# A change to a kernel

A Trainium2 kernel in Tile. Each change is traced through the code before it is run; then its result is given, and at the end why.

## The inputs

From the reference program:

~~~python
kernel_name = 'mk_xattn_ffn_d2_seqx_r8_188b6d'
~~~

The reference program's inputs, by name, type and shape:

~~~text
x: float32 [4, 256, 256]
itok_BxS_13_99985: int32 [4, 256]
ctx_2048: float32 [4, 256, 256]
L0_ffn_Wq: float32 [256, 256]
L0_ffn_Wk: float32 [256, 256]
L0_ffn_Wv: float32 [256, 256]
L0_ffn_Wo: float32 [256, 256]
L0_ffn_w_ln1: float32 [256]
L0_ffn_w_ln2: float32 [256]
L0_ffn_Wr: float32 [8, 256]
L0_ffn_Wg: float32 [8, 512, 256]
L0_ffn_Wu: float32 [8, 512, 256]
L0_ffn_Wd: float32 [8, 256, 512]
L1_xattn_w: float32 [256]
L1_xattn_u: float32 [256]
L1_ffn_w1: float32 [1024, 256]
L1_ffn_w2: float32 [256, 1024]
~~~

## The kernel

This version passes the check below. Parts that the changes do not touch are left out, as marked.

~~~python
from contextlib import ExitStack
import concourse.bass as bass
import concourse.tile as tile
from concourse import mybir
from concourse.ap import dram_disjoint_views
from concourse.masks import make_identity
from concourse._compat import with_exitstack
F32 = mybir.dt.float32
F32R = mybir.dt.float32r
BF16 = mybir.dt.bfloat16
I32 = mybir.dt.int32
U32 = mybir.dt.uint32
AF = mybir.ActivationFunctionType
ALU = mybir.AluOpType
AX = mybir.AxisListType
P = 128
D = 256
NT = 8
NB = 4
NH = 16
NE = 8
CAP = 320
FULL = CAP
NSLOT = NE * CAP
NTOK = NT * P
XW = 260
MAGIC = 12582912.0
NEG = -1.0e30
ROFF = bass.IndirectOffsetOnAxis
LN_EXP = "natural_log_exp_and_others"
def interleave(*jobs):
    live = [[g, n, 0] for g, n in jobs]
    while live:
        j = min(live, key=lambda s: (s[2] + 0.5) / s[1])
        try:
            next(j[0])
            j[2] += 1
        except StopIteration:
            live.remove(j)
@with_exitstack
def kernel_body(ctx, tc, x, tok, ctxT, wqkvT, woS, w_ln1, w_ln2, wrT, wguT, wdT, dec_w, dec_u,
                      w1T, w2T, out, dbg=None):
    nc = tc.nc
    V, A, G, T, S = nc.vector, nc.scalar, nc.gpsimd, nc.tensor, nc.sync
    const = ctx.enter_context(tc.tile_pool(name="const", bufs=1))
    keep = ctx.enter_context(tc.tile_pool(name="keep", bufs=1))
    sm = ctx.enter_context(tc.tile_pool(name="sm", bufs=2))
    ps = ctx.enter_context(tc.tile_pool(name="ps", bufs=2, space=bass.MemoryType.PSUM))
    dram = ctx.enter_context(tc.tile_pool(name="dram", bufs=1, space=bass.MemoryType.DRAM))
    p_s1 = tc.tile_pool(name="p_s1", bufs=2, side="right")
    s1 = p_s1.__enter__()
    count = [0]
    PSB = {"S": 3, "X": 2, "M": 2, "O": 1}
    def psum(tag, shape, dt=F32):
        count[0] += 1
        return ps.tile(shape, dt, tag=tag, name=f"ps{tag}{count[0]}", bufs=PSB[tag])
    def small(tag, shape, dt=F32, bufs=None):
        count[0] += 1
        return sm.tile(shape, dt, tag=tag, name=f"{tag}_{count[0]}", bufs=bufs)
    def dump(name, ap, sel=None):
        if dbg is not None and name in dbg:
            S.dma_start(dbg[name] if sel is None else dbg[name][:, sel], ap)
    x1 = keep.tile([P, NT, D], F32, name="x1")
    ctx_sb = keep.tile([P, 4, 2, D], F32, name="ctx_sb")
    ctx_hi = s1.tile([P, 4, 2, D], F32R, name="ctx_hi", bufs=1)
    ctx_lo = s1.tile([P, 4, 2, D], F32R, name="ctx_lo", bufs=1)
    tok_i = const.tile([P, NT], I32, name="tok_i")
    def load_x(b):
        S.dma_start(x1[:, 2 * b:2 * b + 2, :], x[256 * b:256 * b + 256, :].rearrange("(t p) d -> p t d", p=P))
    def load_ctx(e):
        A.dma_start(ctx_sb[:, e], ctxT[e].rearrange("(c p) i -> p c i", p=P))
    load_x(0)
    load_ctx(0)
    load_x(1)
    load_ctx(1)
    A.dma_start(tok_i, tok.rearrange("(t p) -> p t", p=P))
    load_ctx(2)
    load_x(2)
    load_ctx(3)
    load_x(3)
    mhalf = const.tile([P, 2], F32, name="mhalf")
    V.memset(mhalf, -0.5)
    ident = const.tile([P, P], F32, name="ident")
    make_identity(nc, ident)
    ident_h = const.tile([P, P], BF16, name="ident_h")
    ones_h = const.tile([P, P], BF16, name="ones_h")
    tri_h = const.tile([P, P], BF16, name="tri_h")
    mask_h = const.tile([P, 4, P], BF16, name="mask_h")
    mask2_h = const.tile([P, 2, 256], BF16, name="mask2_h")
    iota8 = const.tile([P, NE], F32, name="iota8")
    dumpi = const.tile([P, NB, 2, 2], F32, name="dumpi")
    ones_w = const.tile([P, D], F32, name="ones_w")
    ones_f = ones_w[:, :P]
    zeros = const.tile([P, XW], F32, name="zeros")
    wr_sb = const.tile([P, 2, NE], F32, name="wr_sb")
    ln1_c = const.tile([P, 2, 1], F32, name="ln1_c")
    ln2_c = const.tile([P, 2, 1], F32, name="ln2_c")
    dwu = const.tile([P, 2, 2], F32, name="dwu")
    wB = const.tile([P, 2, 256], F32, name="wB")
    magic = const.tile([P, 1], F32, name="magic")
    XS = dram.tile([NSLOT + 2 * NTOK, XW], F32, name="XS")
    YS = dram.tile([NSLOT, D], F32, name="YS")
    XF = dram.tile([NTOK, D], F32, name="XF")
    XR = dram.tile([NTOK, D], F32, name="XR")
    XSv = dram_disjoint_views(XS, 16)
    def constants():
# ... lines 107 to 111 left out
        G.affine_select(out=tri_h, in_=ones_h, pattern=[[1, P]], base=0, channel_multiplier=-1,
                        compare_op=ALU.is_gt, fill=0.0)
        V.memset(mask_h, 0.0)
        G.affine_select(out=mask_h, in_=mask_h, pattern=[[0, 4], [-1, P]], base=0, channel_multiplier=1,
                        compare_op=ALU.is_ge, fill=NEG)
        V.memset(mask2_h, 0.0)
        G.affine_select(out=mask2_h, in_=mask2_h, pattern=[[0, 2], [-1, 256]], base=P, channel_multiplier=1,
                        compare_op=ALU.is_ge, fill=NEG)
        G.iota(iota8, pattern=[[1, NE]], base=0, channel_multiplier=0, allow_small_or_imprecise_dtypes=True)
        G.iota(dumpi, pattern=[[256, NB], [1024, 2], [P, 2]], base=NSLOT, channel_multiplier=1,
               allow_small_or_imprecise_dtypes=True)
        A.dma_start(ln1_c[:, :, 0], w_ln1.rearrange("(c p) -> p c", p=P))
        A.dma_start(ln2_c[:, :, 0], w_ln2.rearrange("(c p) -> p c", p=P))
        A.dma_start(wr_sb, wrT.rearrange("(c p) f -> p c f", p=P))
        A.dma_start(dwu[:, :, 0], dec_w.rearrange("(c p) -> p c", p=P))
        A.dma_start(dwu[:, :, 1], dec_u.rearrange("(c p) -> p c", p=P))
    def zero_slots():
        S.dma_start(XS[:NSLOT].rearrange("(c p) d -> p c d", p=P), zeros[:, None, :].to_broadcast([P, NSLOT // P, XW]))
    def mm3(o, lhi, llo, rhi, rlo, start, stop):
        T.matmul(o, lhsT=lhi, rhs=rlo, start=start, stop=False)
        T.matmul(o, lhsT=llo, rhs=rhi, start=False, stop=False)
        T.matmul(o, lhsT=lhi, rhs=rhi, start=False, stop=stop)
    def stats(key, aps):
        n = len(aps)
        st = small("st" + key, [P, n, 6])
        mv = small("mv" + key, [P, n, 2])
        for i, a in enumerate(aps):
            V.bn_stats(st[:, i], a)
        for i, a in enumerate(aps):
            V.bn_aggr(mv[:, i], st[:, i])
        return mv
    def rsq(key, ms):
        n = ms.shape[1]
        ve = small("ve" + key, [P, n])
        V.tensor_scalar(ve, ms, 1e-5, None, ALU.add)
        r = small("rs" + key, [P, n])
        G.tensor_tensor(r, ve, mhalf[:, :n], ALU.pow)
        return r
    def neg_bias(key, mv, r):
        nb = small("nb" + key, [P, mv.shape[1], 1])
        V.scalar_tensor_tensor(nb, mv[:, :, 0:1], -1.0, r[:, :, None], ALU.mult, ALU.mult)
        return nb
    def layernorm(key, aps, outs, on_act=False):
        mv = stats(key, aps)
        r = rsq(key, mv[:, :, 1])
        if on_act:
            nb = neg_bias(key, mv, r)
        for i, (a, o) in enumerate(zip(aps, outs)):
            if on_act:
                A.activation(o, a, AF.Identity, bias=nb[:, i], scale=r[:, i:i + 1])
            else:
                V.tensor_scalar(o, a, mv[:, i, 0:1], r[:, i:i + 1], ALU.subtract, ALU.mult)
    def recip_neg(pool, d, nm):
        r0 = pool.tile([P, 2, 256], F32, tag="r0", name=f"r0{nm}")
        A.activation(r0, d, AF.Ln)
        A.activation(r0, r0, AF.Exp, scale=-1.0)
        V.tensor_tensor(d, d, r0, ALU.mult)
        V.scalar_tensor_tensor(d, d, -2.0, r0, ALU.add, ALU.mult)
        return d
    def transpose2(tag, tiles):
        pt = psum(tag, [P, 2, 2, P])
        for c in range(2):
            for i in range(2):
                T.transpose(pt[:, c, i], tiles[i][:, c * P:(c + 1) * P], ident)
        return pt.rearrange("p c i n -> p c (i n)")
    def split_act(hi, lo, src, scale=None):
        if scale is None:
            A.copy(hi, src)
            V.tensor_tensor(lo, src, hi.bitcast(F32), ALU.subtract)
        else:
            A.activation(hi, src, AF.Copy, scale=scale)
            V.scalar_tensor_tensor(lo, src, scale, hi.bitcast(F32), ALU.mult, ALU.subtract)
    emask = const.tile([P, 4, NT], F32, name="emask")
    xnT_hi = s1.tile([P, 2, NTOK], F32R, name="xnT_hi", bufs=1)
    xnT_lo = s1.tile([P, 2, NTOK], F32R, name="xnT_lo", bufs=1)
    def first_mask():
        tokf = const.tile([P, NT], F32, name="tokf")
        V.tensor_copy(tokf, tok_i)
        ge = const.tile([P, 3, NT], F32, name="ge")
        for k in range(3):
            V.tensor_scalar(ge[:, k], tokf, 3125.0 * (k + 1), None, ALU.is_ge)
        V.tensor_scalar(emask[:, 0], ge[:, 0], -1.0, 1.0, ALU.mult, ALU.add)
        V.tensor_tensor(emask[:, 1:3], ge[:, 0:2], ge[:, 1:3], ALU.subtract)
        V.tensor_copy(emask[:, 3], ge[:, 2])
    def first_norm(b):
        xn = [s1.tile([P, D], F32, tag=f"xn{i}", name=f"xn{b}_{i}", bufs=1) for i in range(2)]
        layernorm("a", [x1[:, 2 * b + i] for i in range(2)], xn)
        pt = transpose2("M", xn)
        bs = slice(256 * b, 256 * b + 256)
        split_act(xnT_hi[:, :, bs], xnT_lo[:, :, bs], pt)
    def ctx_split(e):
        A.copy(ctx_hi[:, e], ctx_sb[:, e])
        G.tensor_tensor(ctx_lo[:, e], ctx_sb[:, e], ctx_hi[:, e].bitcast(F32), ALU.subtract)
    def first_up(n, e, m, g):
        ns = slice(512 * n, 512 * n + 512)
        ph = psum("S", [P, 512])
        for k in range(2):
            mm3(ph, ctx_hi[:, e, k, m * P:(m + 1) * P], ctx_lo[:, e, k, m * P:(m + 1) * P],
                xnT_hi[:, k, ns], xnT_lo[:, k, ns], k == 0, k == 1)
        sil = s1.tile([P, 512], F32, tag="sil", name=f"sil{n}{e}{m}")
        A.activation(sil, ph, AF.Silu)
        V.tensor_tensor(sil, ph, sil, ALU.mult)
        A.copy(g[0][:, m], sil)
        V.tensor_tensor(g[1][:, m], sil, g[0][:, m].bitcast(F32), ALU.subtract)
    def first_down(n, e, tp, g):
        py = psum("X", [P, 2, D])
        for i in range(2):
            tt = 2 * tp + i
            for k in range(2):
                mm3(py[:, i], g[0][:, k, tt * P:(tt + 1) * P], g[1][:, k, tt * P:(tt + 1) * P],
                    ctx_hi[:, e, k], ctx_lo[:, e, k], k == 0, k == 1)
        for i in range(2):
            t = 4 * n + 2 * tp + i
            V.scalar_tensor_tensor(x1[:, t], py[:, i], emask[:, e, t:t + 1], x1[:, t], ALU.mult, ALU.add)
    def first_half(n):
        prev = None
        for e in range(4):
            g = [s1.tile([P, 2, 512], F32R, tag=f"g{j}", name=f"g{j}{n}{e}") for j in range(2)]
            for m in range(2):
                first_up(n, e, m, g)
                yield
                if prev is not None:
                    first_down(n, e - 1, m, prev)
                    yield
            prev = g
        for m in range(2):
            first_down(n, 3, m, prev)
            yield
    p_at = tc.tile_pool(name="p_at", bufs=2)
    at = p_at.__enter__()
    wqkv_hi = at.tile([P, 2, 3 * D], F32R, name="wqkv_hi", bufs=1)
    wqkv_lo = at.tile([P, 2, 3 * D], F32R, name="wqkv_lo", bufs=1)
    wo_sb = at.tile([P, 4, D], F32, name="wo_sb", bufs=1)
    vs = [at.tile([P, 2, NH, 32], F32, name=f"vs{i}", bufs=1) for i in range(2)]
    QK = [at.tile([P, 2, 8, 256], F32R, name=f"QK{i}", bufs=1) for i in range(2)]
    DQK = [dram.tile([2, 2, 66, 2048], F32, name=f"DQK{i}") for i in range(2)]
    DMX = [dram.tile([32, 256], F32, name=f"DMX{i}") for i in range(2)]
    Msum = keep.tile([P, NT, NE], BF16, name="Msum")
    route = keep.tile([P, NT, 4], F32, name="route")
    posi = keep.tile([P, NB, 2, 2], I32, name="posi")
    posg = keep.tile([P, NB, 2, 2], I32, name="posg")
    xins, xTs, ons = {}, {}, {}
    def att_weights():
        src = wqkvT.rearrange("(c p) f -> p c f", p=P)
        G.dma_start(wqkv_hi, src)
        for c in range(2):
            wqraw = at.tile([P, 4 * D], F32, tag="On", name=f"wqraw{c}", bufs=1)[:, :3 * D]
            A.dma_start(wqraw, src[:, c])
            G.tensor_tensor(wqkv_lo[:, c], wqraw, wqkv_hi[:, c].bitcast(F32), ALU.subtract)
        A.dma_start(wo_sb, woS.rearrange("(c p) f -> p c f", p=P))
        for i in range(2):
            G.memset(vs[i], 1.0)
            for a, w in ((0, zeros[:, :D]), (1, ones_w)):
                S.dma_start(DQK[i][a, 0, 48:64].rearrange("d (a n) -> (d a) n", a=8), w)
                S.dma_start(DQK[i][a, 0, 64:66].rearrange("d (a n) -> (d a) n", a=8), w[:16])
                S.dma_start(DQK[i][a, 1, 48:62].rearrange("d (a n) -> (d a) n", a=8), w[:112])
    def att_in(b):
        tl = [2 * b, 2 * b + 1]
        dqk = DQK[b % 2]
        xts = [x1[:, t] for t in tl]
        mv = stats("b", xts)
        r = rsq("b", mv[:, :, 1])
        ms = small("msb", [P, 2])
        V.tensor_tensor(ms, r, r, ALU.mult)
        V.tensor_tensor(ms, ms, mv[:, :, 1], ALU.mult)
        r1 = rsq("b1", ms)
        nb = neg_bias("b", mv, r)
        rr = small("rrb", [P, 2])
        V.tensor_tensor(rr, r, r1, ALU.mult)
        yield
        xr = [at.tile([P, D], F32, tag=f"xr{i}", name=f"xr{b}_{i}", bufs=1) for i in range(2)]
        for i in range(2):
            V.tensor_scalar(xr[i], xts[i], mv[:, i, 0:1], rr[:, i:i + 1], ALU.subtract, ALU.mult)
        xin = at.tile([P, 2, D], F32, tag="xin", name=f"xin{b}", bufs=3)
        xins[b] = xin
        for i in range(2):
            A.activation(xin[:, i], xts[i], AF.Identity, bias=nb[:, i], scale=r[:, i:i + 1])
        pt = transpose2("M", xr)
        xT_hi = at.tile([P, 2, 256], F32R, tag="xT_hi", name=f"xThi{b}", bufs=1)
        xT_lo = at.tile([P, 2, 256], F32R, tag="xT_lo", name=f"xTlo{b}", bufs=1)
        for c in range(2):
            split_act(xT_hi[:, c], xT_lo[:, c], pt[:, c], ln1_c[:, c])
        yield
        for j, nm in enumerate("qk"):
            pq = psum("M", [P, 2, 256])
            for hg in range(2):
                cs = slice(j * D + hg * P, j * D + (hg + 1) * P)
                for k in range(2):
                    mm3(pq[:, hg], wqkv_hi[:, k, cs], wqkv_lo[:, k, cs], xT_hi[:, k], xT_lo[:, k], k == 0, k == 1)
            qh = at.tile([P, 2, 256], F32R, tag="qh", name=f"{nm}h{b}")
            ql = at.tile([P, 2, 256], F32R, tag="ql", name=f"{nm}l{b}")
            split_act(qh, ql, pq)
            parts = (qh, ql, qh) if nm == "q" else (qh, qh, ql)
            for r_, part in enumerate(parts):
                S.dma_start(dqk[j, :, 16 * r_:16 * r_ + 16].rearrange("r d (t n) -> r (d t) n", t=4),
                            part.bitcast(F32).rearrange("p g n -> p (g n)"))
            yield
        xTs[b] = (xT_hi, xT_lo)
    def att_load(b):
        vsb, QKb, dqk = vs[b % 2], QK[b % 2], DQK[b % 2]
        xT_hi, xT_lo = xTs[b]
        G.dma_start(QKb, dqk.rearrange("a r d (t n) -> (r d) a t n", t=8)[:P])
        pv = psum("M", [P, 2, 256])
        for i in range(2):
            for k in range(2):
                mm3(pv[:, i], xT_hi[:, k, i * P:(i + 1) * P], xT_lo[:, k, i * P:(i + 1) * P],
                    wqkv_hi[:, k, 2 * D:], wqkv_lo[:, k, 2 * D:], k == 0, k == 1)
        A.copy(vsb[:, :, :, :16], pv.rearrange("p i (h d) -> p i h d", h=NH))
        yield
    ROWS1 = (slice(0, 48), slice(64, 114))
    ROWS2 = (slice(0, 64), slice(64, 114))
    def att_max(b):
        QKb = QK[b % 2]
        mx = small("mx", [P, 2, 2, 8])
        for q, n in ((0, 4), (1, 2)):
            mask = mask_h if q == 0 else mask2_h
            for g in range(8 // n):
                pp = [psum("X", [P, n, P * (q + 1)]) for _ in range(2)]
                for par in range(2):
                    T.matmul(pp[par], lhsT=ident_h, rhs=mask, start=True, stop=False)
                for tt in range(n):
                    for par in range(2):
                        t = n * g + tt
                        T.matmul(pp[par][:, tt], lhsT=QKb[ROWS1[par], 0, t, q * P:(q + 1) * P],
                                 rhs=QKb[ROWS1[par], 1, t, :P * (q + 1)], start=False, stop=(tt == n - 1))
                for par in range(2):
                    V.reduce_max(mx[:, q, par, n * g:n * g + n], pp[par], AX.X)
                yield
        mh = small("mh", [P, 4, 2, 8], F32R)
        mxv = mx.rearrange("p q r t -> p (q r) t")
        V.tensor_scalar(mh[:, :, 0], mxv, -1.0, None, ALU.mult)
        V.scalar_tensor_tensor(mh[:, :, 1], mxv, -1.0, mh[:, :, 0].bitcast(F32), ALU.mult, ALU.subtract)
        pm = psum("M", [P, 256])
        for q in range(2):
            T.transpose(pm[:32, q * P:(q + 1) * P],
                        mh[:, 2 * q:2 * q + 2].rearrange("p r a t -> p (r a t)").bitcast(F32), ident)
        mT = small("mT", [32, 256])
        A.copy(mT, pm[:32])
        S.dma_start(DMX[b % 2], mT)
        G.dma_start(QKb[62:66, 0], DMX[b % 2].rearrange("(a t) n -> a t n", t=8))
        yield
    def att_mix(b):
        vsb, QKb = vs[b % 2], QK[b % 2]
        Pt0 = at.tile([P, NH, 256], F32, tag="Pt0", name=f"Pt0_{b}", bufs=1)
        Pt1 = at.tile([P, NH, P], F32, tag="Pt1", name=f"Pt1_{b}", bufs=1)
        On = at.tile([P, 4, 256], F32, tag="On", name=f"On{b}", bufs=1)
        ons[b] = On
        def scores(k, g, n):
            pp = [psum("S", [P, n, P * (2 - k)]) for _ in range(2)]
            for tt in range(n):
                for par in range(2):
                    t = n * g + tt
                    T.matmul(pp[par][:, tt], lhsT=QKb[ROWS2[par], 1, t, k * P:(k + 1) * P],
                             rhs=QKb[ROWS2[par], 0, t, k * P:], start=True, stop=True)
            for par in range(2):
                o = (Pt1 if k else Pt0)[:, 2 * n * g + par:2 * n * (g + 1):2]
                A.activation(o, pp[par], AF.Exp, scale=0.25)
                d = o[:, :, :P]
                G.affine_select(out=d, in_=d, pattern=[[0, n], [1, P]], base=0,
                                channel_multiplier=-1, compare_op=ALU.is_ge, fill=0.0)
        for g2 in range(2):
            scores(1, g2, 4)
            yield
            scores(0, 2 * g2, 2)
            yield
            scores(0, 2 * g2 + 1, 2)
            yield
            po = psum("O", [P, 2, 256])
            for gg in range(2):
                h0 = 8 * g2 + 4 * gg
                for v, pr, lo, st, sp in ((0, Pt0[:, :, :P], 0, True, True), (0, Pt0[:, :, P:], P, True, False),
                                          (1, Pt1, P, False, True)):
                    for j in range(4):
                        T.matmul(po[32 * j:32 * j + 32, gg, lo:lo + P], lhsT=vsb[:, v, h0 + j], rhs=pr[:, h0 + j],
                                 start=st, stop=sp, tile_position=(0, 32 * j))
            L = at.tile([P, 2, 256], F32, tag="L", name=f"L{b}{g2}")
            V.stream_shuffle(L, po, mask=[16] * 32)
            nrc = recip_neg(at, L, f"L{b}{g2}")
            V.scalar_tensor_tensor(On[:, 2 * g2:2 * g2 + 2], po, -1.0, nrc, ALU.mult, ALU.mult)
            yield
    def att_out(b):
        tl = [2 * b, 2 * b + 1]
        On = ons[b]
        xa = at.tile([P, 2, D], F32, tag="xa", name=f"xa{b}")
        pw = psum("M", [P, 2, D])
        for i in range(2):
            for g in range(4):
# ... lines 399 to 401 left out
        S.dma_start(XR[256 * b:256 * b + 256].rearrange("(t p) d -> p t d", p=P), x1[:, 2 * b:2 * b + 2])
        dump("xa", xa, slice(2 * b, 2 * b + 2))
        yield
        mv2 = stats("c", [xa[:, i] for i in range(2)])
        ms2 = small("msc", [P, 2])
        V.tensor_tensor(ms2, mv2[:, :, 0], mv2[:, :, 0], ALU.mult)
        V.tensor_tensor(ms2, ms2, mv2[:, :, 1], ALU.add)
        r2 = rsq("c", ms2)
        xf = at.tile([P, 2, XW], F32, tag="xf", name=f"xf{b}")
# ... lines 411 to 413 left out
        xfT = at.tile([P, 2, 256], F32, tag="xfT", name=f"xfT{b}", bufs=1)
        pt = transpose2("M", [xf[:, i] for i in range(2)])
        for c in range(2):
            A.activation(xfT[:, c], pt[:, c], AF.Copy, scale=ln2_c[:, c])
        yield
        pr = psum("M", [P, 2, NE])
        for i in range(2):
            for k in range(2):
# ... lines 422 to 431 left out
        M = small("M", [P, 2, 2, NE])
# ... lines 433 to 436 left out
        prk = psum("M", [P, 2, NE])
# ... lines 438 to 452 left out
        V.tensor_copy(xf[:, :, D + 2:D + 3], rt[:, :, 2:3])
        V.memset(xf[:, :, D + 3:], 0.0)
        yield
        for k in range(2):
# ... lines 457 to 470 left out
        for i in range(2):
            for k in range(2):
                G.indirect_dma_start(out=XSv[4 * b + 2 * k + i],
                                     out_offset=ROFF(ap=posi[:, b, k, i:i + 1], axis=0),
                                     in_=xf[:, i], in_offset=None)
        yield
    TS = [(0, P), (P, P), (2 * P, CAP - 2 * P)]
    wts = {}
    def exp_weights_up(e):
        wg_hi = wp.tile([P, 2, 1024], F32R, tag="wg_hi", name=f"wghi{e}")
        wg_lo = wp.tile([P, 2, 1024], F32R, tag="wg_lo", name=f"wglo{e}")
        sg = wguT[e].rearrange("(c p) f -> p c f", p=P)
        G.dma_start(wg_hi, sg)
        for c in range(2):
            wraw = wp.tile([P, 1024], F32, tag="wraw", name=f"wraw{e}{c}", bufs=1)
            S.dma_start(wraw, sg[:, c])
            G.tensor_tensor(wg_lo[:, c], wraw, wg_hi[:, c].bitcast(F32), ALU.subtract)
        wts[e] = (wg_hi, wg_lo)
    def exp_weights_down(e):
        wd_hi = wp.tile([P, 4, D], F32R, tag="wd_hi", name=f"wdhi{e}")
        wd_lo = wp.tile([P, 4, D], F32R, tag="wd_lo", name=f"wdlo{e}")
        sd = wdT[e].rearrange("(c p) f -> p c f", p=P)
        G.dma_start(wd_hi, sd)
        wraw = wp.tile([P, 1024], F32, tag="wraw", name=f"wraw{e}d", bufs=1).rearrange("p (c f) -> p c f", c=4)
        S.dma_start(wraw, sd)
        G.tensor_tensor(wd_lo, wraw, wd_hi.bitcast(F32), ALU.subtract)
        wts[e] += (wd_hi, wd_lo)
    xes = {}
    def exp_load(e):
        xs = mo.tile([P, 3, XW], F32, tag="xs", name=f"xs{e}", bufs=3)
        S.dma_start(xs[:, 0:2], XS[e * CAP:e * CAP + 256].rearrange("(c p) d -> p c d", p=P))
        S.dma_start(xs[:CAP - 256, 2], XS[e * CAP + 256:e * CAP + CAP])
        xes[e] = (xs,)
    def exp_in(e):
        xs = xes[e][0]
        pe = small("pe", [P, 3, 1], bufs=3)
        for lo, hi, n in ((0, 2, P), (2, 3, CAP - 256)):
            V.tensor_scalar(pe[:n, lo:hi], xs[:n, lo:hi, D + 2:D + 3], float(e), None, ALU.is_equal)
            V.tensor_tensor(pe[:n, lo:hi], pe[:n, lo:hi], xs[:n, lo:hi, D + 1:D + 2], ALU.mult)
            V.tensor_tensor(pe[:n, lo:hi], pe[:n, lo:hi], xs[:n, lo:hi, D:D + 1], ALU.add)
        xe_hi = mo.tile([P, 2, CAP], F32R, tag="xe_hi", name=f"xehi{e}")
        xe_lo = mo.tile([P, 2, CAP], F32R, tag="xe_lo", name=f"xelo{e}")
        for c in range(2):
            pt = psum("M", [P, CAP])
            for i, (o, n) in enumerate(TS):
                T.transpose(pt[:, o:o + n], xs[:n, i, c * P:(c + 1) * P], ident[:n, :n])
            split_act(xe_hi[:, c], xe_lo[:, c], pt, ln2_c[:, c])
        xes[e] = (xe_hi, xe_lo, pe)
    def exp_up(e, m, a):
        wg_hi, wg_lo = wts[e][:2]
        xe_hi, xe_lo, _ = xes[e]
# ... lines 522 to 526 left out
        sl = mo.tile([P, CAP], F32, tag="sl", name=f"sl{e}{m}")
        A.activation(sl, pgu[0], AF.Silu)
        ac = mo.tile([P, CAP], F32, tag="ac", name=f"ac{e}{m}")
# ... lines 530 to 532 left out
    def exp_down(e, i, a, ye):
        wd_hi, wd_lo = wts[e][2:]
        o, n = TS[i]
        py = psum("O" if i == 1 else "M", [P, D])
        for k in range(4):
            mm3(py[:n], a[0][:, k, o:o + n], a[1][:, k, o:o + n], wd_hi[:, k], wd_lo[:, k], k == 0, k == 3)
        A.activation(ye[:n, i], py[:n], AF.Copy, scale=xes[e][2][:n, i])
    def exp_store(e, ye):
        S.dma_start(YS[e * CAP:e * CAP + 256].rearrange("(c p) d -> p c d", p=P), ye[:, 0:2])
        S.dma_start(YS[e * CAP + 256:e * CAP + CAP], ye[:CAP - 256, 2])
# ... lines 543 to 551 left out
    interleave((first_half(0), 16))
    zero_slots()
    for b in range(2, NB):
        first_norm(b)
    def chain(*gens):
        for g in gens:
            yield from g
    interleave((first_half(1), 16), (chain(att_in(0), att_load(0), att_max(0), att_in(1)), 17))
    p_s1.__exit__(None, None, None)
    wp = ctx.enter_context(tc.tile_pool(name="wp", bufs=2, side="right"))
    for c in range(2):
        G.tensor_copy(wB[:, c], dwu[:, c, 0:1].to_broadcast([P, 256]))
    tc.keep_in_program_order(A.preload_act_table_set(LN_EXP))
    interleave((att_mix(0), 8), (chain(att_load(1), att_max(1)), 8), (att_in(2), 4))
    exp_weights_up(0)
    exp_weights_down(0)
    interleave((att_mix(1), 8), (chain(att_load(2), att_max(2)), 8), (att_in(3), 4), (att_out(0), 4))
    exp_weights_up(1)
    exp_weights_down(1)
    interleave((att_mix(2), 8), (chain(att_load(3), att_max(3)), 8), (att_out(1), 4))
    interleave((att_mix(3), 8), (att_out(2), 4))
    interleave((att_out(3), 4))
    p_at.__exit__(None, None, None)
    pc = psum("M", [P, NE])
    for t in range(NT):
        T.matmul(pc, lhsT=ones_h, rhs=Msum[:, t], start=(t == 0), stop=(t == NT - 1))
    most = const.tile([P, 2], F32, name="most")
    V.reduce_max(most[:, 0:1], pc, AX.X)
    most_i = const.tile([P, 1], I32, name="most_i")
    V.tensor_copy(most_i, most[:, 0:1])
    keep2 = ctx.enter_context(tc.tile_pool(name="keep2", bufs=1))
    p_mo = tc.tile_pool(name="p_mo", bufs=2)
# ... lines 584 to 586 left out
    exp_in(0)
    prev = None
    for e in range(NE):
        a = [mo.tile([P, 4, CAP], F32R, tag=f"a{j}", name=f"a{j}{e}") for j in range(2)]
# ... lines 591 to 598 left out
        if e + 3 < NE:
            exp_load(e + 3)
        if e + 2 < NE:
            exp_weights_up(e + 2)
            if e > 0:
                exp_weights_down(e + 1)
        elif e + 1 < NE:
            exp_weights_down(e + 1)
        prev = (a, mo.tile([P, 3, D], F32, tag="ye", name=f"ye{e}"))
# ... lines 608 to 610 left out
    def quant_w(nm, wT, nch, width):
        raw = mo.tile([P, nch, width], F32, tag="wq_raw", name=f"{nm}_raw", bufs=1)
        S.dma_start(raw, wT.rearrange("(c p) f -> p c f", p=P))
        wq = keep2.tile([P, nch, width], BF16, name=f"{nm}_q")
        s1_ = small("s1", [P, 1])
        V.tensor_reduce(s1_, raw, AX.XY, ALU.add, apply_absolute_value=True)
        pz = psum("M", [P, 1])
        T.matmul(pz, lhsT=ones_f, rhs=s1_, start=True, stop=True)
        sc = const.tile([P, 2], F32, name=f"{nm}_sc")
        V.tensor_scalar(sc[:, 0:1], pz, 1.0 / (nch * P * width), 1e-5, ALU.mult, ALU.max)
        V.reciprocal(sc[:, 1:2], sc[:, 0:1])
        V.tensor_scalar(raw, raw, sc[:, 1:2], 1.0, ALU.mult, ALU.min)
        V.tensor_scalar(raw, raw, -1.0, MAGIC, ALU.max, ALU.add)
        V.tensor_scalar(wq, raw, -MAGIC, None, ALU.add)
        return wq, sc
    w1q, sc1 = quant_w("w1", w1T, 2, 1024)
    w2q, sc2 = quant_w("w2", w2T, 8, D)
    p_mo.__exit__(None, None, None)
    p_tl = tc.tile_pool(name="p_tl", bufs=2)
    tl_ = p_tl.__enter__()
    def gather(b):
        for k in range(2):
            for i in range(2):
                G.indirect_dma_start(out=x1[:, 2 * b + i], out_offset=None, in_=YS,
                                     in_offset=ROFF(ap=posg[:, b, k, i:i + 1], axis=0), compute_op=ALU.add)
        dump("x2", x1[:, 2 * b:2 * b + 2], slice(2 * b, 2 * b + 2))
    def wkv(b):
        x2 = [x1[:, 2 * b + i] for i in range(2)]
        kk = [tl_.tile([P, D], F32, tag=f"kk{i}", name=f"kk{b}_{i}") for i in range(2)]
        layernorm("d", x2, kk, on_act=True)
        kT = tl_.tile([P, 2, 256], F32, tag="kT", name=f"kT{b}")
        A.copy(kT, transpose2("S", kk))
        yield
        oo = tl_.tile([P, 2, 257], F32, tag="oo", name=f"oo{b}")
# ... lines 645 to 647 left out
        dl = tl_.tile([P, 2, 256], F32, tag="dl", name=f"dl{b}")
        V.tensor_tensor(dl, kT, oo[:, :, :256], ALU.subtract)
        z = tl_.tile([P, 4, 2, 256], F32, tag="z", name=f"z{b}")
        ew = tl_.tile([P, 4, 2, 256], F32, tag="ew", name=f"ew{b}")
# ... lines 652 to 659 left out
        ev2 = tl_.tile([P, 2, 256], F32, tag="ev2", name=f"ev2{b}")
        G.tensor_tensor(ev2, e2, vb, ALU.mult)
        ev1 = tl_.tile([P, 2, 256], F32, tag="ev1", name=f"ev1{b}")
        G.tensor_tensor(ev1, e1, vb, ALU.mult)
        pq = tl_.tile([P, 2, 2, 257], F32, tag="pq", name=f"pq{b}")
        G.memset(pq[:, :, :, 0:1], 0.0)
        nu = tl_.tile([P, 2, 256], F32, tag="nu", name=f"nu{b}")
        de = tl_.tile([P, 2, 256], F32, tag="de", name=f"de{b}")
# ... lines 668 to 684 left out
        yield
    def act_scale(key, zt, bufs):
        am = small("am" + key, [P, 4], bufs=bufs)
        V.tensor_reduce(am[:, 0:1], zt, AX.X, ALU.max, apply_absolute_value=True)
        V.tensor_scalar(am[:, 0:1], am[:, 0:1], 1e-5, None, ALU.max)
        V.reciprocal(am[:, 1:2], am[:, 0:1])
        V.tensor_scalar(am[:, 1:2], am[:, 1:2], 127.0, None, ALU.mult)
        return am
    ffn_state = {}
    def ffn_in(b):
        zz = [tl_.tile([P, D], F32, tag=f"zz{i}", name=f"zz{b}_{i}") for i in range(2)]
        layernorm("e", [x1[:, 2 * b + i] for i in range(2)], zz, on_act=True)
        for i in range(2):
# ... lines 698 to 700 left out
            zq = tl_.tile([P, D], BF16, tag="zq", name=f"zq{t}")
# ... lines 702 to 705 left out
            zqT = tl_.tile([P, 2, P], BF16, tag="zqT", name=f"zqT{t}", bufs=8)
# ... lines 707 to 710 left out
    def ffn_out(t):
        am, zqT = ffn_state[t]
        hh = tl_.tile([P, 1024], F32, tag="hh", name=f"hh{t}")
# ... lines 714 to 721 left out
        A.activation(hh, hh, AF.Identity, bias=magic, scale=bm[:, 1:2])
        hq = tl_.tile([P, 1024], BF16, tag="hq", name=f"hq{t}")
# ... lines 724 to 728 left out
        hqT = tl_.tile([P, 8, P], BF16, tag="hqT", name=f"hqT{t}")
# ... lines 730 to 735 left out
        yo = tl_.tile([P, D], F32, tag="yo", name=f"yo{t}")
# ... lines 737 to 739 left out
    def tail():
        interleave((wkv(0), 4))
        interleave((wkv(1), 4), (ffn_in(0), 2))
        interleave((wkv(2), 4), (ffn_in(1), 2))
        interleave((wkv(3), 4), (ffn_in(2), 2))
        interleave((ffn_in(3), 2), (ffn_out(0), 4), (ffn_out(1), 4))
        for t in range(2, NT, 2):
            interleave((ffn_out(t), 4), (ffn_out(t + 1), 4))
# ... lines 748 to 753 left out
    with tc.If(full > FULL):
        p_gp = tc.tile_pool(name="p_gp", bufs=2)
        gp = p_gp.__enter__()
        xT = gp.tile([P, 2, NTOK], F32, name="g_xT", bufs=1)
        for b in range(NB):
            bs = slice(256 * b, 256 * b + 256)
            S.dma_start(x1[:, 2 * b:2 * b + 2], XR[bs].rearrange("(t p) d -> p t d", p=P))
            gx = gp.tile([P, 2, D], F32, tag="gx", name=f"gx{b}")
# ... lines 762 to 765 left out
        for e in range(NE):
            wg = gp.tile([P, 2, 1024], F32, tag="gwg", name=f"gwg{e}")
            S.dma_start(wg, wguT[e].rearrange("(c p) f -> p c f", p=P))
            wd = gp.tile([P, 4, D], F32, tag="gwd", name=f"gwd{e}")
            S.dma_start(wd, wdT[e].rearrange("(c p) f -> p c f", p=P))
            cw = gp.tile([P, 2, NT], F32, tag="gcw", name=f"gcw{e}")
# ... lines 772 to 775 left out
            for n in range(2):
                ac = gp.tile([P, 4, 512], F32, tag="gac", name=f"gac{e}{n}")
# ... lines 778 to 792 left out
        p_tl = tc.tile_pool(name="p_tg", bufs=2)
# ... lines 794 to 798 left out
    def c(a):
        return np.ascontiguousarray(a)
    wo = np.asarray(i["L0_ffn_Wo"]).T.reshape(NH, 16, D)
    woS = np.zeros((NH, 32, D), wo.dtype)
# ... lines 803 to 823 left out
def kernel(**inputs):
# ... lines 825 to 830 left out
    for name, a in host.items():
        arrays[f"in_{name}"] = a
        args[name] = nc.dram_tensor(f"in_{name}", a.shape, mybir.dt.from_np(a.dtype), kind="ExternalInput").ap()
    o = nc.dram_tensor("out_0", (NTOK, D), F32, kind="ExternalOutput").ap()
# ... lines 835 to 839 left out
~~~

## The check

Each version is built for the chip and then run in the instruction-level simulator with its race detector on. The run must end, and the outputs must be finite and agree with the reference within bounds. A version can fail by a data race, a semaphore race, a deadlock, NaN or inf, wrong values, a read of memory that it has not written, or a refusal by the build. The simulator fills memory that was never written with NaN and refuses most reads of bytes that still belong to an earlier tile. Tile gives a tile its slot at its first write; tiles of one tag take their slots in the order in which the code first writes them, while other ready work may be reordered; a deadlock over slots is found when the kernel is built.

## Change 1, to the kernel above

~~~diff
--- before.py
+++ after.py
@@ -27,7 +27,23 @@
 MAGIC = 12582912.0
 NEG = -1.0e30
 ROFF = bass.IndirectOffsetOnAxis
+LOAD = 11.0
+ROWS = 7.0
 LN_EXP = "natural_log_exp_and_others"
+def weave(*streams):
+    now = 0.0
+    live = [[g, 0.0] for g in streams]
+    while live:
+        nxt = next((s for s in live if s[1] <= now), None)
+        if nxt is None:
+            nxt = min(live, key=lambda s: s[1])
+            now = nxt[1]
+        try:
+            busy, delay = next(nxt[0])
+            now += busy
+            nxt[1] = now + delay
+        except StopIteration:
+            live.remove(nxt)
 def interleave(*jobs):
     live = [[g, n, 0] for g, n in jobs]
     while live:
@@ -68,15 +84,15 @@
     def load_x(b):
         S.dma_start(x1[:, 2 * b:2 * b + 2, :], x[256 * b:256 * b + 256, :].rearrange("(t p) d -> p t d", p=P))
     def load_ctx(e):
-        A.dma_start(ctx_sb[:, e], ctxT[e].rearrange("(c p) i -> p c i", p=P))
+        S.dma_start(ctx_sb[:, e], ctxT[e].rearrange("(c p) i -> p c i", p=P))
     load_x(0)
+    load_x(1)
     load_ctx(0)
-    load_x(1)
+    S.dma_start(tok_i, tok.rearrange("(t p) -> p t", p=P))
     load_ctx(1)
-    A.dma_start(tok_i, tok.rearrange("(t p) -> p t", p=P))
     load_ctx(2)
+    load_ctx(3)
     load_x(2)
-    load_ctx(3)
     load_x(3)
     mhalf = const.tile([P, 2], F32, name="mhalf")
     V.memset(mhalf, -0.5)
@@ -120,11 +136,11 @@
         G.iota(iota8, pattern=[[1, NE]], base=0, channel_multiplier=0, allow_small_or_imprecise_dtypes=True)
         G.iota(dumpi, pattern=[[256, NB], [1024, 2], [P, 2]], base=NSLOT, channel_multiplier=1,
                allow_small_or_imprecise_dtypes=True)
-        A.dma_start(ln1_c[:, :, 0], w_ln1.rearrange("(c p) -> p c", p=P))
-        A.dma_start(ln2_c[:, :, 0], w_ln2.rearrange("(c p) -> p c", p=P))
-        A.dma_start(wr_sb, wrT.rearrange("(c p) f -> p c f", p=P))
-        A.dma_start(dwu[:, :, 0], dec_w.rearrange("(c p) -> p c", p=P))
-        A.dma_start(dwu[:, :, 1], dec_u.rearrange("(c p) -> p c", p=P))
+        S.dma_start(ln1_c[:, :, 0], w_ln1.rearrange("(c p) -> p c", p=P))
+        S.dma_start(ln2_c[:, :, 0], w_ln2.rearrange("(c p) -> p c", p=P))
+        S.dma_start(wr_sb, wrT.rearrange("(c p) f -> p c f", p=P))
+        S.dma_start(dwu[:, :, 0], dec_w.rearrange("(c p) -> p c", p=P))
+        S.dma_start(dwu[:, :, 1], dec_u.rearrange("(c p) -> p c", p=P))
     def zero_slots():
         S.dma_start(XS[:NSLOT].rearrange("(c p) d -> p c d", p=P), zeros[:, None, :].to_broadcast([P, NSLOT // P, XW]))
     def mm3(o, lhi, llo, rhi, rlo, start, stop):
@@ -214,7 +230,7 @@
         A.copy(g[0][:, m], sil)
         V.tensor_tensor(g[1][:, m], sil, g[0][:, m].bitcast(F32), ALU.subtract)
     def first_down(n, e, tp, g):
-        py = psum("X", [P, 2, D])
+        py = psum("O", [P, 2, D])
         for i in range(2):
             tt = 2 * tp + i
             for k in range(2):
@@ -223,51 +239,57 @@
         for i in range(2):
             t = 4 * n + 2 * tp + i
             V.scalar_tensor_tensor(x1[:, t], py[:, i], emask[:, e, t:t + 1], x1[:, t], ALU.mult, ALU.add)
+    done = set()
     def first_half(n):
         prev = None
         for e in range(4):
             g = [s1.tile([P, 2, 512], F32R, tag=f"g{j}", name=f"g{j}{n}{e}") for j in range(2)]
             for m in range(2):
                 first_up(n, e, m, g)
-                yield
+                yield 1.28, 0
                 if prev is not None:
                     first_down(n, e - 1, m, prev)
-                    yield
+                    yield 1.28, 0
             prev = g
+        yield 0, 2.0
         for m in range(2):
             first_down(n, 3, m, prev)
-            yield
+            yield 1.28, 0
+        done.add(("first", n))
     p_at = tc.tile_pool(name="p_at", bufs=2)
     at = p_at.__enter__()
-    wqkv_hi = at.tile([P, 2, 3 * D], F32R, name="wqkv_hi", bufs=1)
-    wqkv_lo = at.tile([P, 2, 3 * D], F32R, name="wqkv_lo", bufs=1)
+    p_in = tc.tile_pool(name="p_in", bufs=2)
+    ain = p_in.__enter__()
+    wqkv_hi = ain.tile([P, 2, 3 * D], F32R, name="wqkv_hi", bufs=1)
+    wqkv_lo = ain.tile([P, 2, 3 * D], F32R, name="wqkv_lo", bufs=1)
     wo_sb = at.tile([P, 4, D], F32, name="wo_sb", bufs=1)
     vs = [at.tile([P, 2, NH, 32], F32, name=f"vs{i}", bufs=1) for i in range(2)]
     QK = [at.tile([P, 2, 8, 256], F32R, name=f"QK{i}", bufs=1) for i in range(2)]
-    DQK = [dram.tile([2, 2, 66, 2048], F32, name=f"DQK{i}") for i in range(2)]
+    DQK = [dram.tile([2, 2, 66, 2048], F32, name=f"DQK{i}") for i in range(3)]
     DMX = [dram.tile([32, 256], F32, name=f"DMX{i}") for i in range(2)]
     Msum = keep.tile([P, NT, NE], BF16, name="Msum")
     route = keep.tile([P, NT, 4], F32, name="route")
     posi = keep.tile([P, NB, 2, 2], I32, name="posi")
     posg = keep.tile([P, NB, 2, 2], I32, name="posg")
-    xins, xTs, ons = {}, {}, {}
+    xins, ons = {}, {}
     def att_weights():
         src = wqkvT.rearrange("(c p) f -> p c f", p=P)
         G.dma_start(wqkv_hi, src)
         for c in range(2):
-            wqraw = at.tile([P, 4 * D], F32, tag="On", name=f"wqraw{c}", bufs=1)[:, :3 * D]
-            A.dma_start(wqraw, src[:, c])
+            wqraw = at.tile([P, 4 * D], F32, tag="On", name=f"wqraw{c}")[:, :3 * D]
+            S.dma_start(wqraw, src[:, c])
             G.tensor_tensor(wqkv_lo[:, c], wqraw, wqkv_hi[:, c].bitcast(F32), ALU.subtract)
-        A.dma_start(wo_sb, woS.rearrange("(c p) f -> p c f", p=P))
-        for i in range(2):
-            G.memset(vs[i], 1.0)
+        S.dma_start(wo_sb, woS.rearrange("(c p) f -> p c f", p=P))
+        for i in range(3):
+            if i < 2:
+                G.memset(vs[i], 1.0)
             for a, w in ((0, zeros[:, :D]), (1, ones_w)):
                 S.dma_start(DQK[i][a, 0, 48:64].rearrange("d (a n) -> (d a) n", a=8), w)
                 S.dma_start(DQK[i][a, 0, 64:66].rearrange("d (a n) -> (d a) n", a=8), w[:16])
                 S.dma_start(DQK[i][a, 1, 48:62].rearrange("d (a n) -> (d a) n", a=8), w[:112])
     def att_in(b):
         tl = [2 * b, 2 * b + 1]
-        dqk = DQK[b % 2]
+        dqk = DQK[b % 3]
         xts = [x1[:, t] for t in tl]
         mv = stats("b", xts)
         r = rsq("b", mv[:, :, 1])
@@ -278,8 +300,8 @@
         nb = neg_bias("b", mv, r)
         rr = small("rrb", [P, 2])
         V.tensor_tensor(rr, r, r1, ALU.mult)
-        yield
-        xr = [at.tile([P, D], F32, tag=f"xr{i}", name=f"xr{b}_{i}", bufs=1) for i in range(2)]
+        yield 0, 4.0
+        xr = [ain.tile([P, D], F32, tag=f"xr{i}", name=f"xr{b}_{i}", bufs=1) for i in range(2)]
         for i in range(2):
             V.tensor_scalar(xr[i], xts[i], mv[:, i, 0:1], rr[:, i:i + 1], ALU.subtract, ALU.mult)
         xin = at.tile([P, 2, D], F32, tag="xin", name=f"xin{b}", bufs=3)
@@ -287,29 +309,28 @@
         for i in range(2):
             A.activation(xin[:, i], xts[i], AF.Identity, bias=nb[:, i], scale=r[:, i:i + 1])
         pt = transpose2("M", xr)
-        xT_hi = at.tile([P, 2, 256], F32R, tag="xT_hi", name=f"xThi{b}", bufs=1)
-        xT_lo = at.tile([P, 2, 256], F32R, tag="xT_lo", name=f"xTlo{b}", bufs=1)
+        xT_hi = ain.tile([P, 2, 256], F32R, tag="xT_hi", name=f"xThi{b}", bufs=1)
+        xT_lo = ain.tile([P, 2, 256], F32R, tag="xT_lo", name=f"xTlo{b}", bufs=1)
         for c in range(2):
             split_act(xT_hi[:, c], xT_lo[:, c], pt[:, c], ln1_c[:, c])
-        yield
+        yield 0.85, 1.8
         for j, nm in enumerate("qk"):
             pq = psum("M", [P, 2, 256])
             for hg in range(2):
                 cs = slice(j * D + hg * P, j * D + (hg + 1) * P)
                 for k in range(2):
                     mm3(pq[:, hg], wqkv_hi[:, k, cs], wqkv_lo[:, k, cs], xT_hi[:, k], xT_lo[:, k], k == 0, k == 1)
-            qh = at.tile([P, 2, 256], F32R, tag="qh", name=f"{nm}h{b}")
-            ql = at.tile([P, 2, 256], F32R, tag="ql", name=f"{nm}l{b}")
+            qh = ain.tile([P, 2, 256], F32R, tag="qh", name=f"{nm}h{b}")
+            ql = ain.tile([P, 2, 256], F32R, tag="ql", name=f"{nm}l{b}")
             split_act(qh, ql, pq)
             parts = (qh, ql, qh) if nm == "q" else (qh, qh, ql)
             for r_, part in enumerate(parts):
                 S.dma_start(dqk[j, :, 16 * r_:16 * r_ + 16].rearrange("r d (t n) -> r (d t) n", t=4),
                             part.bitcast(F32).rearrange("p g n -> p (g n)"))
-            yield
-        xTs[b] = (xT_hi, xT_lo)
-    def att_load(b):
-        vsb, QKb, dqk = vs[b % 2], QK[b % 2], DQK[b % 2]
-        xT_hi, xT_lo = xTs[b]
+            yield 1.28, 0
+        while b >= 3 and ("mix", b - 3) not in done:
+            yield 0, 1.0
+        vsb, QKb = vs[b % 3], QK[b % 3]
         G.dma_start(QKb, dqk.rearrange("a r d (t n) -> (r d) a t n", t=8)[:P])
         pv = psum("M", [P, 2, 256])
         for i in range(2):
@@ -317,11 +338,11 @@
                 mm3(pv[:, i], xT_hi[:, k, i * P:(i + 1) * P], xT_lo[:, k, i * P:(i + 1) * P],
                     wqkv_hi[:, k, 2 * D:], wqkv_lo[:, k, 2 * D:], k == 0, k == 1)
         A.copy(vsb[:, :, :, :16], pv.rearrange("p i (h d) -> p i h d", h=NH))
-        yield
+        yield 1.28, LOAD
     ROWS1 = (slice(0, 48), slice(64, 114))
     ROWS2 = (slice(0, 64), slice(64, 114))
     def att_max(b):
-        QKb = QK[b % 2]
+        QKb = QK[b % 3]
         mx = small("mx", [P, 2, 2, 8])
         for q, n in ((0, 4), (1, 2)):
             mask = mask_h if q == 0 else mask2_h
@@ -336,7 +357,8 @@
                                  rhs=QKb[ROWS1[par], 1, t, :P * (q + 1)], start=False, stop=(tt == n - 1))
                 for par in range(2):
                     V.reduce_max(mx[:, q, par, n * g:n * g + n], pp[par], AX.X)
-                yield
+                yield 1.28 - 0.43 * q, 0
+        yield 0, 1.6
         mh = small("mh", [P, 4, 2, 8], F32R)
         mxv = mx.rearrange("p q r t -> p (q r) t")
         V.tensor_scalar(mh[:, :, 0], mxv, -1.0, None, ALU.mult)
@@ -349,12 +371,12 @@
         A.copy(mT, pm[:32])
         S.dma_start(DMX[b % 2], mT)
         G.dma_start(QKb[62:66, 0], DMX[b % 2].rearrange("(a t) n -> a t n", t=8))
-        yield
+        yield 0.43, ROWS
     def att_mix(b):
-        vsb, QKb = vs[b % 2], QK[b % 2]
+        vsb, QKb = vs[b % 3], QK[b % 3]
         Pt0 = at.tile([P, NH, 256], F32, tag="Pt0", name=f"Pt0_{b}", bufs=1)
         Pt1 = at.tile([P, NH, P], F32, tag="Pt1", name=f"Pt1_{b}", bufs=1)
-        On = at.tile([P, 4, 256], F32, tag="On", name=f"On{b}", bufs=1)
+        On = at.tile([P, 4, 256], F32, tag="On", name=f"On{b}")
         ons[b] = On
         def scores(k, g, n):
             pp = [psum("S", [P, n, P * (2 - k)]) for _ in range(2)]
@@ -371,11 +393,11 @@
                                 channel_multiplier=-1, compare_op=ALU.is_ge, fill=0.0)
         for g2 in range(2):
             scores(1, g2, 4)
-            yield
+            yield 0.86, 0
             scores(0, 2 * g2, 2)
-            yield
+            yield 0.43, 0
             scores(0, 2 * g2 + 1, 2)
-            yield
+            yield 0.43, 3.0
             po = psum("O", [P, 2, 256])
             for gg in range(2):
                 h0 = 8 * g2 + 4 * gg
@@ -388,11 +410,13 @@
             V.stream_shuffle(L, po, mask=[16] * 32)
             nrc = recip_neg(at, L, f"L{b}{g2}")
             V.scalar_tensor_tensor(On[:, 2 * g2:2 * g2 + 2], po, -1.0, nrc, ALU.mult, ALU.mult)
-            yield
+            yield 1.5, 0
+        done.add(("mix", b))
+        yield 0, 5.0
     def att_out(b):
         tl = [2 * b, 2 * b + 1]
         On = ons[b]
-        xa = at.tile([P, 2, D], F32, tag="xa", name=f"xa{b}")
+        xa = at.tile([P, 2, D], F32, tag="xa", name=f"xa{b}", bufs=1)
         pw = psum("M", [P, 2, D])
         for i in range(2):
             for g in range(4):
@@ -401,13 +425,13 @@
         G.tensor_tensor(x1[:, 2 * b:2 * b + 2], x1[:, 2 * b:2 * b + 2], xa, ALU.add)
         S.dma_start(XR[256 * b:256 * b + 256].rearrange("(t p) d -> p t d", p=P), x1[:, 2 * b:2 * b + 2])
         dump("xa", xa, slice(2 * b, 2 * b + 2))
-        yield
+        yield 3.4, 4.0
         mv2 = stats("c", [xa[:, i] for i in range(2)])
         ms2 = small("msc", [P, 2])
         V.tensor_tensor(ms2, mv2[:, :, 0], mv2[:, :, 0], ALU.mult)
         V.tensor_tensor(ms2, ms2, mv2[:, :, 1], ALU.add)
         r2 = rsq("c", ms2)
-        xf = at.tile([P, 2, XW], F32, tag="xf", name=f"xf{b}")
+        xf = at.tile([P, 2, XW], F32, tag="xf", name=f"xf{b}", bufs=1)
         for i, t in enumerate(tl):
             V.tensor_scalar(xf[:, i, :D], xa[:, i], r2[:, i:i + 1], None, ALU.mult)
         S.dma_start(XF[256 * b:256 * b + 256].rearrange("(t p) d -> p t d", p=P), xf[:, :, :D])
@@ -415,7 +439,7 @@
         pt = transpose2("M", [xf[:, i] for i in range(2)])
         for c in range(2):
             A.activation(xfT[:, c], pt[:, c], AF.Copy, scale=ln2_c[:, c])
-        yield
+        yield 0.85, 1.3
         pr = psum("M", [P, 2, NE])
         for i in range(2):
             for k in range(2):
@@ -434,6 +458,7 @@
             V.tensor_tensor(M[:, k], idf[:, k, :, None].to_broadcast([P, 2, NE]),
                             iota8[:, None, :].to_broadcast([P, 2, NE]), ALU.is_equal)
         V.tensor_tensor(Msum[:, 2 * b:2 * b + 2], M[:, 0], M[:, 1], ALU.add)
+        yield 0.1, 1.8
         prk = psum("M", [P, 2, NE])
         for i, t in enumerate(tl):
             for t2 in range(t):
@@ -452,7 +477,7 @@
         V.tensor_tensor(xf[:, :, D + 1], rt[:, :, 0], rt[:, :, 1], ALU.subtract)
         V.tensor_copy(xf[:, :, D + 2:D + 3], rt[:, :, 2:3])
         V.memset(xf[:, :, D + 3:], 0.0)
-        yield
+        yield 0.5, 2.0
         for k in range(2):
             V.tensor_tensor(M[:, k], M[:, k], prk, ALU.mult)
         rank = small("rank", [P, 2, 2])
@@ -473,25 +498,27 @@
                 G.indirect_dma_start(out=XSv[4 * b + 2 * k + i],
                                      out_offset=ROFF(ap=posi[:, b, k, i:i + 1], axis=0),
                                      in_=xf[:, i], in_offset=None)
-        yield
+        yield 0, 0
     TS = [(0, P), (P, P), (2 * P, CAP - 2 * P)]
-    wts = {}
+    wts, wps = {}, {}
     def exp_weights_up(e):
+        wp = wps[e % 3]
         wg_hi = wp.tile([P, 2, 1024], F32R, tag="wg_hi", name=f"wghi{e}")
         wg_lo = wp.tile([P, 2, 1024], F32R, tag="wg_lo", name=f"wglo{e}")
         sg = wguT[e].rearrange("(c p) f -> p c f", p=P)
         G.dma_start(wg_hi, sg)
         for c in range(2):
-            wraw = wp.tile([P, 1024], F32, tag="wraw", name=f"wraw{e}{c}", bufs=1)
+            wraw = wps[0].tile([P, 1024], F32, tag="wraw", name=f"wraw{e}{c}")
             S.dma_start(wraw, sg[:, c])
             G.tensor_tensor(wg_lo[:, c], wraw, wg_hi[:, c].bitcast(F32), ALU.subtract)
         wts[e] = (wg_hi, wg_lo)
     def exp_weights_down(e):
+        wp = wps[e % 3]
         wd_hi = wp.tile([P, 4, D], F32R, tag="wd_hi", name=f"wdhi{e}")
         wd_lo = wp.tile([P, 4, D], F32R, tag="wd_lo", name=f"wdlo{e}")
         sd = wdT[e].rearrange("(c p) f -> p c f", p=P)
         G.dma_start(wd_hi, sd)
-        wraw = wp.tile([P, 1024], F32, tag="wraw", name=f"wraw{e}d", bufs=1).rearrange("p (c f) -> p c f", c=4)
+        wraw = wps[0].tile([P, 1024], F32, tag="wraw", name=f"wraw{e}d").rearrange("p (c f) -> p c f", c=4)
         S.dma_start(wraw, sd)
         G.tensor_tensor(wd_lo, wraw, wd_hi.bitcast(F32), ALU.subtract)
         wts[e] += (wd_hi, wd_lo)
@@ -549,29 +576,45 @@
     att_weights()
     ctx_split(2)
     ctx_split(3)
-    interleave((first_half(0), 16))
-    zero_slots()
-    for b in range(2, NB):
-        first_norm(b)
-    def chain(*gens):
-        for g in gens:
-            yield from g
-    interleave((first_half(1), 16), (chain(att_in(0), att_load(0), att_max(0), att_in(1)), 17))
-    p_s1.__exit__(None, None, None)
-    wp = ctx.enter_context(tc.tile_pool(name="wp", bufs=2, side="right"))
-    for c in range(2):
-        G.tensor_copy(wB[:, c], dwu[:, c, 0:1].to_broadcast([P, 256]))
-    tc.keep_in_program_order(A.preload_act_table_set(LN_EXP))
-    interleave((att_mix(0), 8), (chain(att_load(1), att_max(1)), 8), (att_in(2), 4))
-    exp_weights_up(0)
-    exp_weights_down(0)
-    interleave((att_mix(1), 8), (chain(att_load(2), att_max(2)), 8), (att_in(3), 4), (att_out(0), 4))
-    exp_weights_up(1)
-    exp_weights_down(1)
-    interleave((att_mix(2), 8), (chain(att_load(3), att_max(3)), 8), (att_out(1), 4))
-    interleave((att_mix(3), 8), (att_out(2), 4))
-    interleave((att_out(3), 4))
+    p_rt = ExitStack()
+    def batch(b):
+        while ("first", b // 2) not in done:
+            yield 0, 1.0
+        yield 0, 2.0
+        while b == 2 and len(QK) < 3:
+            yield 0, 1.0
+        yield from att_in(b)
+        if b == 3:
+            p_in.__exit__(None, None, None)
+            wps[1] = p_rt.enter_context(tc.tile_pool(name="wp1", bufs=1, side="right"))
+            exp_weights_up(1)
+            exp_weights_down(1)
+        yield from att_max(b)
+        while b and ("mix", b - 1) not in done:
+            yield 0, 0.5
+        yield from att_mix(b)
+        yield from att_out(b)
+    def first():
+        yield from first_half(0)
+        zero_slots()
+        for b in range(2, NB):
+            first_norm(b)
+        yield from first_half(1)
+        p_s1.__exit__(None, None, None)
+        at2 = p_rt.enter_context(tc.tile_pool(name="at2", bufs=1, side="right"))
+        vs.append(at2.tile([P, 2, NH, 32], F32, name="vs2"))
+        QK.append(at2.tile([P, 2, 8, 256], F32R, name="QK2"))
+        G.memset(vs[2], 1.0)
+        wps[0] = p_rt.enter_context(tc.tile_pool(name="wp0", bufs=1, side="right"))
+        for c in range(2):
+            G.tensor_copy(wB[:, c], dwu[:, c, 0:1].to_broadcast([P, 256]))
+        tc.keep_in_program_order(A.preload_act_table_set(LN_EXP))
+        exp_weights_up(0)
+        exp_weights_down(0)
+    with tc.manual_schedule(engines={mybir.EngineType.PE}):
+        weave(*[batch(b) for b in range(NB)], first())
     p_at.__exit__(None, None, None)
+    wps[2] = p_rt.enter_context(tc.tile_pool(name="wp2", bufs=1, side="right"))
     pc = psum("M", [P, NE])
     for t in range(NT):
         T.matmul(pc, lhsT=ones_h, rhs=Msum[:, t], start=(t == 0), stop=(t == NT - 1))
@@ -584,6 +627,8 @@
     mo = p_mo.__enter__()
     for e in range(3):
         exp_load(e)
+    exp_weights_up(2)
+    exp_weights_down(2)
     exp_in(0)
     prev = None
     for e in range(NE):
@@ -596,14 +641,11 @@
                 exp_down(e - 1, m - 1, *prev)
         if prev is not None:
             exp_store(e - 1, prev[1])
+            if e + 2 < NE and e > 0:
+                exp_weights_down(e + 2)
         if e + 3 < NE:
             exp_load(e + 3)
-        if e + 2 < NE:
-            exp_weights_up(e + 2)
-            if e > 0:
-                exp_weights_down(e + 1)
-        elif e + 1 < NE:
-            exp_weights_down(e + 1)
+            exp_weights_up(e + 3)
         prev = (a, mo.tile([P, 3, D], F32, tag="ye", name=f"ye{e}"))
     for i in range(3):
         exp_down(NE - 1, i, *prev)
@@ -626,6 +668,7 @@
     w1q, sc1 = quant_w("w1", w1T, 2, 1024)
     w2q, sc2 = quant_w("w2", w2T, 8, D)
     p_mo.__exit__(None, None, None)
+    p_rt.close()
     p_tl = tc.tile_pool(name="p_tl", bufs=2)
     tl_ = p_tl.__enter__()
     def gather(b):
~~~

### Trace

1. Hunks in order. (a) `weave`, `LOAD`, `ROWS`: a trace-time ordering over generators that yield `(busy, delay)`. (b) ctx, tok and constant loads move from the A to the S queue and are reordered. (c) `first_down` uses PSUM tag "O" (1 bank) instead of "X". (d) `first_half` yields tuples and marks `done`. (e) New pool `p_in` takes `wqkv_*`, `xr*`, `xT_*`, `qh`, `ql`; `DQK` has 3 copies; `On`/`wqraw` get 2 slots. (f) `att_load` is folded into `att_in`; indices become `b % 3`. (g) `att_max`, `att_mix`, `att_out` have new yields; `xa`, `xf` get 1 slot. (h) Expert weights use pools `wps[e % 3]`, with `wraw` in `wps[0]`. (i) The driver becomes `batch`/`first` under `manual_schedule` for PE. (j) Expert weight prefetch is shifted, and `p_rt.close()` is added.

2. Loads. The ctx, tok and norm-vector tiles keep their names and destinations; only the issuing queue differs. Both queues are HWDGE, and Tile places completion waits on each consumer. Every load stays traced before its use, so nothing changes for readers.

3. Space while `p_s1` is open. Old `at`, bytes per partition: 12288 wqkv + 4096 wo + 8192 vs + 32768 QK + 4096 On + 6144 xin + 2048 xr + 4096 xT + 8192 qh/ql + 24576 Pt + 4096 L + 4096 r0 + 4096 xa + 4160 xf + 2048 xfT = 124992, plus unseen tiles. New `at` + `p_in`: On +4096, xa −2048, xf −2080, so 124960. That is 32 less than the passing code at the same peak.

4. Space later. `p_s1` holds ctx 16384, xnT 16384, xn 2048, sil 4096, g 16384 = 55296. After its exit the right side receives `at2` 4096 + 16384 = 20480 and `wp0` 24576 + 4096 = 28672: 49152, below 55296. `wp1` (24576) opens after `p_in` (26624) is closed: 73728 against 81920 freed. After `p_at` goes, `wp2` brings the right side to 98304; `mo` needs about 59.5 KB, `keep2` 8 KB, and const, keep and sm about 30 KB: near 196 KB against the 208 KiB usable per the Trainium skill's SBUF page. Fits.

5. Pool nesting. Left: `p_at`, then `p_in`, with `p_in` popped first. Right: `p_s1` popped before `at2`, `wp0`, `wp1`, `wp2` are pushed, and `ExitStack` pops those in reverse. `p_in` exits in `batch(3)` after `att_in(3)`. Is `att_in(2)` complete by then? Batches 2 and 3 poll at the same times with busy 0, so they leave the `("first", 1)` loop together. Batch 2 comes first in `live`, and its q, k and v steps have delay 0 between them, so batch 3 cannot slip in. All of `att_in(2)` is traced before q of batch 3.

6. Does `QK[2]` exist in time? `first()` adds `("first", 1)` and appends `vs`, `QK` in one `next`, with no yield between. `while b == 2 and len(QK) < 3` guards as well. `vs[2]` gets `G.memset(vs[2], 1.0)` before `A.copy` writes columns 0..15, so column 16 is 1.0 for the shuffle. `DQK[2]` gets its constant rows because the fill loop runs `range(3)`. `QK[2]` is loaded over all 128 partitions. Nothing unwritten is read.

7. Reuse by batch 3: `3 % 3 = 0`. Its `dqk` writes are traced after batch 0's `G.dma_start(QKb, ...)`, so a write-after-read edge on the DRAM tile orders them. Its load of `QK[0]` and copy into `vs[0]` follow `("mix", 0) in done`, so every matmul of `att_mix(0)` is already traced. `DMX[b % 2]` for batch 2 likewise follows batch 0's read.

8. PE is now in program order, so a slot deadlock could now come from a PE instruction waiting, directly or through its data, on a slot freed only by a later PE instruction. `xT_hi` has one slot: `xT_hi(1)` waits for `pv(0)`, and `xT_hi(3)` for `pv(2)`. Trips with batch 2 at t: `transpose2` at t to t+0.85; batch 3's at t+0.85 to t+1.7; batch 2 ready again at t+2.65, batch 3 at t+3.5. Batch 2's q, k, v precede batch 3's q. Meanwhile `pt(3)` holds one of two "M" banks until `pv(2)`; does the other suffice? q, k, pv of batch 2 pass through it in turn, each freed by A and V instructions that need no later matmul. `prk(0)`, if it holds that bank, is freed by V work alone. No cycle.

9. `xf` and `xa`, one slot each. `xf(1)` waits for batch 0's scatter, which needs `prk(0)`. With mix 0 done at T: `att_out(0)` starts near T+5, xf near T+12.4, prk near T+16.5, with top priority. Mix 1 takes at least 2 × 6.22 = 12.4, then 5 of delay, 3.4 busy and 4 of delay: its xf transposes come near T+25. Contention cannot invert this, since batch 0 outranks batch 1; pairs 1–2 and 2–3 repeat it. The same margin places `Msum` writes of batch b before `range(t)` reads of it in batch b+1.

10. `On`, two slots: `On(2)` needs `pw(0)`, and mix 2 waits for mix 1, far beyond T+5. `Pt0`/`Pt1` have one slot, and mix b+1 waits for `("mix", b)`. `xin` has 3: `xin(3)` may be traced before `att_out(0)` frees `xin(0)`. Its write is on ScalarE, which is outside the manual set, and only `att_out(3)` reads it, so no earlier matmul depends on it.

11. "O", one bank: `first_down` and `po` now alternate. Each tile is written wholly within one step, then drained by V (and A for Ln/Exp) without a later matmul. Its `[P, 2, 256]` F32 shape fills exactly 2 KiB. `g` tiles: `g(e)` needs `first_down(e-2)`, traced in trip e−1. "S" and "X" pairs are also drained within their steps.

12. Could Exp of `att_mix(0)` fall before Silu of `first_half(1)`? It may, because batch 0 outranks `first`. The Trainium skill's ScalarE page says the back end puts a load before each activation that needs one, so the cost is table switches and values hold.

13. Expert prefetch. Up/down for 0, 1 and 2 precede the loop. Trip e=0: `up(3)` into `wps[0]`, after `exp_up(0)`. e=1: `down(3)` after the three `exp_down(0)`, then `up(4)`. Middle e=4: `down(6)`, `up(7)`. e=5: `down(7)`. e=6, 7: none. Each expert gets up, then down, exactly once before use, and each single `wg` and `wd` slot is released by already traced matmuls. The uses in lines 591–598 and exp_up are partly unseen.

14. Polling always advances `now` by 0.5 or 1.0, and `first` needs no batch, so `weave` ends. `weave` unpacks pairs, and every printed yield inside it is a pair; attention code outside printed lines is not judged.

15. Weighing: no fault was found. The riskiest access is the single-slot `xT_hi(3)` against batch 2's matmuls under fixed PE order; it is closed by batch 2's `yield 1.28, 0` steps and its earlier place in `live`. Some risk remains in how pools opened inside `manual_schedule` behave. The forecast is a pass.

Verdict before the run: it passes the check (chance of passing: 77 in 100).

### Result

The version passed the check.

## Why change 1 passed

A near version deadlocked:

~~~text
DeadlockException: Deadlock detected!
Tile Pt1_1_1149 (needed by I-1161, InstActivation from kernel.py::390) is waiting for a slot of tag 'Pt1' of pool 'p_at' (bufs=1); all of that tag's slots are held by Pt1_0_1085.
Tile psS121_1199 (needed by I-1201, InstMatmult from kernel.py::386) is waiting for a slot of tag 'S' of pool 'ps' (bufs=3); all of that tag's slots are held by psS117_1151, psS118_1152, psS120_1198.
Tile wghi3_2623 (needed by I-2625, InstDMACopy from kernel.py::509) is waiting for a slot of tag 'wg_hi' of pool 'wp0' (bufs=1); all of that tag's slots are held by wghi0_1133.
[cut]
~~~

From that version to this one:

~~~diff
--- before.py
+++ after.py
@@ -591,4 +591,6 @@
             exp_weights_down(1)
         yield from att_max(b)
+        while b and ("mix", b - 1) not in done:
+            yield 0, 0.5
         yield from att_mix(b)
         yield from att_out(b)
@@ -607,4 +609,5 @@
         for c in range(2):
             G.tensor_copy(wB[:, c], dwu[:, c, 0:1].to_broadcast([P, 256]))
+        tc.keep_in_program_order(A.preload_act_table_set(LN_EXP))
         exp_weights_up(0)
         exp_weights_down(0)
~~~

The easiest place to break is `att_mix`. `Pt0` and `Pt1` have `bufs=1`, and `tc.manual_schedule(engines={mybir.EngineType.PE})` keeps the matmuls in traced order. The rule comes from the code and the message: with PE order fixed, a slot that a matmul waits for, directly or through its data or its PSUM slot, must not need a later matmul to free it.

The near version lacks hunk 1. `batch(1)` can then enter `att_mix(1)` while `att_mix(0)` is unfinished, for instance during its `yield 0.43, 3.0` before a `po`. The message shows `Pt1_1_1149` waiting for `Pt1_0_1085`, and `psS121_1199` waiting for "S" slots held by `psS117_1151`, `psS118_1152` and `psS120_1198`. Likely the first two are the batch 1 pair, whose Exp cannot write `Pt1_1`. A later score matmul then stalls on PE ahead of the `po` matmuls that would free `Pt1_0`. The `wghi3_2623` wait on `wghi0_1133` is likely downstream.

`while b and ("mix", b - 1) not in done:` stops this, because `done.add(("mix", b))` follows the last `po` of mix b. In the kernel before the change, separate `interleave` calls finished one mix before the next, and PE was not under manual schedule.

Hunk 2 only preloads an activation table and frees no slot.

On a chip. No chip run of this version is shown, and a pass in the simulator leaves that open.

The trace in hindsight. The forecast was right. Step 10 decided it with "mix b+1 waits for `("mix", b)`"; step 15 ranked `xT_hi(3)` above it as the riskiest place, though the near run broke at `Pt1`. Recounted: 124992 and 124960 bytes, 55296, 49152, 73728 against 81920, 6.22 per `g2` pass, and the prefetch trips. One sentence of step 14 is wrong: a poll has busy 0, so it leaves `now` as it is and moves only its own stream's next time on by 0.5 or 1.0; `now` jumps when no stream is ready, and `weave` still ends. The claim in step 10 that only `att_out(3)` reads `xin(3)`, and the use order in step 13, rested on left-out lines. The pass settles step 15's doubt about pools opened inside `manual_schedule`, and the attention code outside printed lines that step 14 did not judge, for this build and the simulator only.

To carry over. When a change fixes PE program order and weaves independent batches, check for each single-slot tile that the matmuls reading its old contents are traced before any matmul whose PSUM drain must write the new tile; where they are not, as with `xT_hi(3)` in step 8, the matmuls in between must have another free PSUM slot.
